# A change to a kernel

A Trainium2 kernel in raw Bass. Each change is traced through the code before it is run; then its result is given, and at the end why.

## The reference

~~~python
import numpy as np
import jax
import jax.numpy as jnp
def _softmax(x, axis=-1):
    return jax.nn.softmax(x, axis=axis)
def _gelu(x):
    return jax.nn.gelu(x, approximate=True)
def _silu(x):
    return jax.nn.silu(x)
def _sigmoid(x):
    return jax.nn.sigmoid(x)
def _layernorm(x, axis=-1, eps=1e-05):
    m = jnp.mean(x, axis=axis, keepdims=True)
    v = jnp.var(x, axis=axis, keepdims=True)
    return (x - m) / jnp.sqrt(v + eps)
def _scatter_add(tgt, idx, src, axis=0):
    return tgt.at[idx].add(src)
def _segment_sum(src, seg, n):
    return jax.ops.segment_sum(src, seg, n)
kernel_name = 'mk_adj_preln_d1_adj_r2_1bcdfb'
def setup_inputs(seed: int=0):
    np.random.seed(seed)
    _w = jnp.asarray
    def _rec_inputs():
        import jax
        import jax.numpy as jnp
        _gk = jax.random.key(seed)
        x = 7.22e-05 + 1 * jax.random.normal(jax.random.fold_in(_gk, 1), (64, 128, 1024), jnp.float32)
        _a = jax.random.bernoulli(jax.random.fold_in(_gk, 2), 0.015625, (128, 128))
        _a = jnp.logical_or(_a, jnp.swapaxes(_a, -1, -2))
        _a = jnp.logical_or(_a, jnp.eye(128, dtype=bool))
        _af = _a.astype(jnp.float32)
        _af = _af * jax.random.uniform(jax.random.fold_in(_gk, 3), (128, 128), jnp.float32, 0.05, 0.27663)
        adj = _af
        return (x, adj)
    x, adj = _rec_inputs()
    def _L0_gnn_setup():
        import jax, jax.numpy as jnp
        import numpy as np
        N, B, T = (1024, 16, 128)
        key = jax.random.key(seed)
        k1, k2, k3, k4 = jax.random.split(key, 4)
        x = jax.random.normal(k1, (B, T, N), dtype=jnp.float32)
        weight = jax.random.normal(k2, (T, T), dtype=jnp.float32) * (1.0 / np.sqrt(T))
        bias = jax.random.normal(k3, (T,), dtype=jnp.float32) * 0.01
        u = jax.random.uniform(k4, (N * N, 2), dtype=jnp.float32, minval=1e-06, maxval=1.0 - 1e-06)
        gumbel = -jnp.log(-jnp.log(u))
        return {'x': x, 'weight': weight, 'bias': bias, 'gumbel': gumbel}
    _L0_gnn_all = _L0_gnn_setup()
    _L0_gnn_in = {k: v for k, v in _L0_gnn_all.items() if k in ('bias', 'gumbel')}
    del _L0_gnn_all
    return {'x': x, 'adj': adj, 'L0_gnn_bias': _L0_gnn_in['bias'], 'L0_gnn_gumbel': _L0_gnn_in['gumbel']}
def reference(x, adj, L0_gnn_bias, L0_gnn_gumbel):
    import jax
    import jax.numpy as jnp
    def _L0_gnn_ref(x, weight, bias, gumbel):
        import jax, jax.numpy as jnp
        import numpy as np
        N, B, T = (1024, 16, 128)
        xp = jnp.transpose(x, (2, 0, 1))
        n = xp.shape[0]
        xs = jax.lax.stop_gradient(xp)
        x_avg = xs.mean(axis=1)
        x_norm = x_avg / jnp.maximum(jnp.linalg.norm(x_avg, axis=-1, keepdims=True), 1e-12)
        sim = (x_norm @ x_norm.T + 1.0) * 0.5
        sim_flat = sim.reshape(-1)
        score0 = sim_flat + gumbel[:, 0]
        score1 = 1.0 - sim_flat + gumbel[:, 1]
        adj = (score0 > score1).astype(xp.dtype).reshape(n, n)
        adj_sym = jnp.clip(adj + adj.T, 0.0, 1.0)
        nmask = jnp.clip(adj_sym + jnp.eye(n, dtype=xp.dtype), 0.0, 1.0)
        common = nmask @ nmask.T
        max_common = common.max()
        valid = adj_sym * (common > 1.0).astype(xp.dtype) > 0
        struct = jnp.where(valid, common / max_common * common, 0.0)
        W = adj * struct
        deg = W.sum(axis=0)
        dinv = jnp.where(deg > 0, deg ** (-0.5), 0.0)
        Wn = dinv[:, None] * W * dinv[None, :]
        xw = jnp.einsum('nbt,to->nbo', xp, weight)
        out = jnp.einsum('sd,sbt->dbt', Wn, xw) + bias
        return jnp.transpose(out, (1, 2, 0))
    h = jnp.maximum(_layernorm(x, axis=-1), 0.0)
    x = x + _L0_gnn_ref(h, adj, L0_gnn_bias, L0_gnn_gumbel)
    return x
_drawn_inputs = setup_inputs
def setup_inputs(seed=0):
    import zlib
    import numpy as np
    out = dict(_drawn_inputs(seed))
    spreads = {}
    factors = {'L0_gnn_bias': 6.086, 'L0_gnn_gumbel': 8.0}
    for name, (base, spread) in spreads.items():
        noise = np.random.default_rng([zlib.crc32(name.encode()), seed]).standard_normal(out[name].shape)
        drawn = base * np.exp(spread * noise) if base else spread * noise
        out[name] = jnp.asarray(drawn.astype(out[name].dtype))
    for name, factor in factors.items():
        out[name] = (out[name] * factor).astype(out[name].dtype)
    return out
~~~

## The kernel

This version passes the check below. Parts that the changes do not touch are left out, as marked.

~~~python
from contextlib import ExitStack
import concourse.bass as bass
from concourse import mybir
def bass_preln_graph_layer(
    nc: bass.Bass,
    x: bass.AP,
    adj: bass.AP,
    bias: bass.AP,
    gumbel: bass.AP,
    out: bass.AP,
):
    fp32 = mybir.dt.float32
    fp16 = mybir.dt.float16
    bf16 = mybir.dt.bfloat16
    int32 = mybir.dt.int32
    ALU = mybir.AluOpType
    ACT = mybir.ActivationFunctionType
    AX = mybir.AxisListType
    B, T, N = x.shape
    P = 128
    NB = N // P
    HALF = 512
    GROUPS = B // 4
    STREAMED = 3
    G_RING = 6
    LN_EPS = 1e-5
    NORM_EPS = 1e-12
    W_TOP = 2.0 ** 9
    H_UP = 2.0 ** 10
    B_UP = 2.0 ** 12
    C_DOWN = 1.0 / 8
    A_ONE = C_DOWN ** 2
    TINY = 1e-18
    EXPONENT = 0x7F800000
    def entry(g, k):
        return g if k == STREAMED else GROUPS + STREAMED * g + k
    PIECES = [(i, 0, N) for i in range(NB - 1)] + [(NB - 1, 0, HALF), (NB - 1, HALF, N)]
    gumbel_block = gumbel.rearrange("(i p j) c -> i p (j c)", p=P, j=N)
    ctx = ExitStack()
    with ctx:
        def sb(name, shape, dt=fp32):
            return ctx.enter_context(nc.sbuf_tensor(name, shape, dt))
        def sem(name):
            return ctx.enter_context(nc.semaphore(name))
# ... lines 45 to 48 left out
        hring = sb("hring", [P, STREAMED, N])
        adj_m = sb("adj_m", [P, NB, N], fp16)
        nm_m = sb("nm_m", [P, NB, N], fp16)
        gout = sb("gout", [P, 4, N])
        rs_row = sb("rs_row", [P, N])
# ... lines 54 to 70 left out
        x_sq = xring[:, 6, :]
        diag_n = xring[:, 7, :]
        xw_uf = xw_u[:, :, :, :].rearrange("p k a n -> p (k a n)").bitcast(fp32)
        a_hi = adj_m
        a_lo = goutf.bitcast(fp16).rearrange("p (a n) -> p a n", n=N)
        h32_first = [xw_uf[:, N:2 * N], xw_uf[:, 2 * N:3 * N], rs_row[:, :]]
        h32_later = [region_a[:, k, :] for k in range(STREAMED)]
        h16 = [hring[:, k, :].bitcast(fp16).rearrange("p (a n) -> p a n", n=N) for k in range(STREAMED)]
        diag_c = gout[:, 1, 0:HALF].bitcast(bf16)
        diag_r = gout[:, 2, :]
        ones_b = gout[:, 3, 0:P // 2].bitcast(bf16)
        w_in = gout[:, 3, 0:P]
        w_t = gout[:, 3, P:2 * P]
        w_s = sb("w_s", [P, P])
        w16 = sb("w16", [P, 2, P], fp16)
        ones16 = sb("ones16", [P, 2], fp16)
        ident = sb("ident", [P, P])
        ident16 = sb("ident16", [P, P], fp16)
        ones = sb("ones", [P, P])
        bias_c = sb("bias_c", [P, 1])
        l1 = sb("l1", [P, 1])
        w_pow = sb("w_pow", [P, 1])
        w_up = sb("w_up", [P, 1])
        w_back = sb("w_back", [P, 1])
        stats = sb("stats", [P, 2, 4, 2, 6])
        mv = sb("mv", [P, 2, 4, 2])
        ve4 = sb("ve4", [P, 2, 4])
        sd = sb("sd", [P, 2, 4])
        y0 = sb("y0", [P, 2, 4])
        nt = sb("nt", [P, 2, 4])
        rstd = sb("rstd", [P, 2, 4])
        nmr = sb("nmr", [P, 2, 4])
        threes = sb("threes", [P, 4])
        zeros = sb("zeros", [P, 4])
        wait_pad = sb("wait_pad", [P, 1])
        col_v = sb("col_v", [P, NB])
        col_s = sb("col_s", [P, NB])
# ... lines 108 to 111 left out
        dinv_up = sb("dinv_up", [P, NB])
        dinv16 = sb("dinv16", [P, NB], fp16)
        s_col = sb("s_col", [P, NB])
        c_col = sb("c_col", [P, NB])
        r_col = sb("r_col", [P, NB])
        psum = ctx.enter_context(nc.psum_tensor("psum", [P, 8 * HALF], fp32))
        big = [psum[:, 0:N], psum[:, N:2 * N]]
        xwp = [psum[:, 2 * N:3 * N], psum[:, 3 * N:4 * N]]
        sum_ps = big[0]
        wt_ps = big[1][:, 0:P]
        ws_ps = big[1][:, HALF:HALF + P]
        norm_ps = big[1][:, 0:NB]
        deg_ps = xwp[0][:, 0:NB]
        s_ps = xwp[0][:, HALF:HALF + NB]
        c_ps = xwp[0]
        r_ps = xwp[0]
        sym_ps = big + xwp
        consts = sem("consts")
        w_loaded = sem("w_loaded")
        bias_loaded = sem("bias_loaded")
        w_turned = sem("w_turned")
        w_scaled = sem("w_scaled")
        w_back_turned = sem("w_back_turned")
        w_ready = sem("w_ready")
        x_loaded = [sem(f"x_loaded{s}") for s in range(16)]
        g_loaded = [sem(f"g_loaded{s}") for s in range(G_RING)]
        dve_step = sem("dve_step")
        pool_step = sem("pool_step")
        stats_made = sem("stats_made")
        mv_made = sem("mv_made")
        ve_made = sem("ve_made")
        sd_made = sem("sd_made")
        y0_made = sem("y0_made")
        rstd_made = sem("rstd_made")
        h_made = sem("h_made")
        h_used = sem("h_used")
        pool_added = sem("pool_added")
        xw_done = sem("xw_done")
        hi_made = sem("hi_made")
        lo_made = sem("lo_made")
        xsum_made = sem("xsum_made")
        sq_made = sem("sq_made")
        norm_done = sem("norm_done")
        normv_made = sem("normv_made")
        norms_made = sem("norms_made")
        diagn_made = sem("diagn_made")
        rnrow_done = sem("rnrow_done")
        xnrm_made = sem("xnrm_made")
        sim_done = sem("sim_done")
        simh_made = sem("simh_made")
        onem_made = sem("onem_made")
        score0_made = sem("score0_made")
        score1_made = sem("score1_made")
        adj_made = sem("adj_made")
        sym_done = sem("sym_done")
        nm_even = sem("nm_even")
        nm_odd = sem("nm_odd")
        common_done = sem("common_done")
# ... lines 170 to 207 left out
        block = ctx.enter_context(nc.Block())
        def cached_xw(g, part):
            at = (g * 2 + part) * N
            return cache[:, bass.ds(at, N)]
        @block.sync
        def _(sp):
            def load_x(slot, g, k):
                sp.dma_start(x1[slot], x[entry(g, k), :, :]).then_inc(x_loaded[slot], 16)
            def load_gumbel(i):
                sp.dma_start(gum[i % G_RING], gumbel_block[i, :, :]).then_inc(g_loaded[i % G_RING], 16)
# ... lines 218 to 246 left out
            def store(g, k):
                sp.wait_ge(out_made, 4 * g + (k + 1))
                sp.dma_start(out[entry(g, k), :, :], gout[:, k, :]).then_inc(out_stored[k], 16)
            with sp.Fori(0, GROUPS // 2 - 1) as it:
                for s in range(8):
                    store(it * 2 + s // 4, s % 4)
                    load_x(s, it * 2 + (s // 4 + 2), s % 4)
            for s in range(8):
                store(GROUPS - 2 + s // 4, s % 4)
            for k in range(4):
                sp.wait_ge(out_stored[k], 16 * GROUPS)
        @block.gpsimd
        def _(pool):
            step = [0]
            def link(ins):
                step[0] += 1
                ins.then_inc(pool_step, 1)
                pool.wait_ge(pool_step, step[0])
            link(nc.gpsimd.memset(ident[:, :], 0.0))
            link(nc.gpsimd.affine_select(out=ident[:, :], in_=ident[:, :], compare_op=ALU.not_equal, fill=1.0,
                                         base=0, pattern=[[-1, P]], channel_multiplier=1))
            nc.gpsimd.tensor_copy(ident16[:, :], ident[:, :]).then_inc(consts, 1)
            link(nc.gpsimd.memset(ones16[:, :], 1.0))
            nc.gpsimd.memset(ones[:, :], 1.0).then_inc(consts, 1)
            link(nc.gpsimd.memset(threes[:, :], 3.0))
            link(nc.gpsimd.memset(zeros[:, :], 0.0))
            nc.gpsimd.memset(pool_sum, 0.0).then_inc(pool_added, 1)
            def newton(q, kk, y_ready, count, signal, base):
                pool.wait_ge(y_ready, count)
                y, v, t, r, m = y0[:, q, 0:kk], ve4[:, q, 0:kk], nt[:, q, 0:kk], rstd[:, q, 0:kk], nmr[:, q, 0:kk]
                nc.gpsimd.tensor_tensor(t, y, y, ALU.mult).then_inc(pool_step, 1)
                pool.wait_ge(pool_step, base + 1)
                nc.gpsimd.tensor_tensor(t, t, v, ALU.mult).then_inc(pool_step, 1)
                pool.wait_ge(pool_step, base + 2)
                nc.gpsimd.tensor_tensor(t, threes[:, 0:kk], t, ALU.subtract).then_inc(pool_step, 1)
                pool.wait_ge(pool_step, base + 3)
                nc.gpsimd.tensor_tensor(r, y, t, ALU.mult).then_inc(pool_step, 1)
                pool.wait_ge(pool_step, base + 4)
                nc.gpsimd.tensor_tensor(m, mv[:, q, 0:kk, 0], r, ALU.mult).then_inc(pool_step, 1)
                pool.wait_ge(pool_step, base + 5)
                nc.gpsimd.tensor_tensor(m, zeros[:, 0:kk], m, ALU.subtract).then_inc(signal, 1)
            base1 = step[0]
            def add(it, u, k):
                pool.wait_ge(h_made, it * 16 + (4 * u + k + 1))
                pool.wait_ge(pool_added, it * 8 + (2 * u + k + 1))
                nc.gpsimd.tensor_tensor(pool_sum, pool_sum, h1[(4 * u + k) % 8], ALU.add).then_inc(pool_added, 1)
            def pass1(it, first):
                for u in range(4):
                    newton(u % 2, 4, y0_made, it * 4 + (u + 1), rstd_made, it * 20 + (base1 + 5 * u))
                    if not (first and u == 0):
                        add(*((it, u - 1) if u else (it - 1, 3)), 1)
                    add(it, u, 0)
            pass1(0, True)
            with pool.Fori(1, GROUPS // 4) as it:
                pass1(it, False)
            add(GROUPS // 4 - 1, 3, 1)
            for i in range(NB):
                pool.wait_ge(onem_made, i + 1)
                pool.wait_ge(g_loaded[i % G_RING], 16 * (i // G_RING + 1))
                if i >= 2:
                    pool.wait_ge(adj_made, i - 1)
                nc.gpsimd.tensor_tensor(score1[i % 2], one_m[i % 2], gum[i % G_RING][:, 1:2 * N:2],
                                        ALU.add).then_inc(score1_made, 1)
            base2 = base1 + 5 * GROUPS
            newton(0, STREAMED, p_y0, 1, p_rstd, base2)
            for i in range(NB - 1):
                pool.wait_ge(ahi_made, i + 1)
                nc.gpsimd.tensor_tensor(a_lo[:, i, :], a_m[:, i, :], a_hi[:, i, :],
                                        ALU.subtract).then_inc(alo_pool, 1)
            pool.wait_ge(deg_done, 1)
            nc.gpsimd.memset(ones_b, 1.0).then_inc(onesb_made, 1)
            pool.wait_ge(rcol_made, 1)
            for j in range(NB):
                last = nc.gpsimd.tensor_tensor(diag_r[:, j * P:(j + 1) * P], ident[:, :],
                                               r_col[:, j:j + 1].to_broadcast([P, P]), ALU.mult)
            last.then_inc(diagr_made, 1)
            for i in range(0, NB, 2):
                pool.wait_ge(bhi_made, i + 1)
                nc.gpsimd.tensor_tensor(b_lo[:, i, :], a_m[:, i, :], b_hi[:, i, :],
                                        ALU.subtract).then_inc(blo_pool, 1)
            with pool.Fori(1, GROUPS) as g:
                newton(0, STREAMED, p_y0, g + 1, p_rstd, g * 5 + base2)
        @block.scalar
        def _(act):
            def normalise(x_tile, h_tile, q, k, signal):
                ins = nc.scalar.activation(h_tile, x_tile, ACT.Relu, bias=nmr[:, q, k:k + 1],
                                           scale=rstd[:, q, k:k + 1])
                if signal is not None:
                    ins.then_inc(signal, 1)
            def root(q, kk, signal):
                nc.scalar.activation(sd[:, q, 0:kk], ve4[:, q, 0:kk], ACT.Sqrt).then_inc(signal, 1)
            def hi_cached(g, u):
                act.wait_ge(xw_done, g + 1)
                nc.scalar.activation(cached_xw(g, 0), xwp[u], ACT.Copy).then_inc(hi_made, 1)
            act.wait_ge(ve_made, 1)
            root(0, 4, sd_made)
            def pass1(it, first, last):
                for u in range(4):
                    g = it * 4 + u
                    act.wait_ge(rstd_made, g + 1)
                    for k in range(4):
                        if not (first and u < 2):
                            if k < 2:
                                act.wait_ge(pool_added, g * 2 + (k - 2))
                            else:
                                act.wait_ge(h_used if k == 2 else xw_done, g * 2 - 3 if k == 2 else g - 1)
                        normalise(x1[4 * u + k], h1[(4 * u + k) % 8], u % 2, k, h_made)
                    if not (last and u == 3):
                        act.wait_ge(ve_made, g + 2)
                        root((u + 1) % 2, 4, sd_made)
                    if not (first and u == 0):
                        hi_cached(g - 1, (u + 1) % 2)
            pass1(0, True, False)
            with act.Fori(1, GROUPS // 4 - 1) as it:
                pass1(it, False, False)
            pass1(GROUPS // 4 - 1, False, True)
            act.wait_ge(xsum_made, 1)
            nc.scalar.activation(x_sq, x_sum, ACT.Square).then_inc(sq_made, 1)
            hi_cached(GROUPS - 1, 1)
            act.wait_ge(normv_made, 1)
            nc.scalar.activation(col_s[:, :], col_v[:, :], ACT.Sqrt).then_inc(norms_made, 1)
            for i in range(NB):
                act.wait_ge(sim_done, i + 1)
                if i >= 2:
                    act.wait_ge(score0_made, i - 1)
                nc.scalar.activation(sim_h[i % 2], big[i % 2], ACT.Copy, scale=0.5, bias=0.5).then_inc(simh_made, 1)
                act.wait_ge(simh_made, i + 1)
                if i >= 2:
                    act.wait_ge(score1_made, i - 1)
                nc.scalar.activation(one_m[i % 2], sim_h[i % 2], ACT.Copy, scale=-1.0, bias=1.0).then_inc(onem_made, 1)
            for i in range(0, NB, 2):
                act.wait_ge(sym_done, i + 1)
                nc.scalar.activation(nm_m[:, i, :], sym_ps[i % 4], ACT.Sign).then_inc(nm_even, 1)
            def normalise_streamed(x_tile, h32, k):
                normalise(x_tile, h32, 0, k, None)
                normalise(x_tile, h16[k][:, 0, :], 0, k, p_h)
            def high_a(p):
                i, c0, c1 = PIECES[p]
                act.wait_ge(a_made, p + 1)
                nc.scalar.activation(a_hi[:, i, c0:c1], a_m[:, i, c0:c1], ACT.Copy).then_inc(ahi_made, 1)
            for p, (i, c0, c1) in enumerate(PIECES):
                act.wait_ge(common_done, p + 1)
                nc.scalar.activation(a_m[:, i, c0:c1], big[i % 2][:, c0:c1], ACT.Square,
                                     scale=C_DOWN).then_inc(sq_common, 1)
# ... lines 391 to 393 left out
                if i == 0:
                    act.wait_ge(p_ve, 1)
                    root(0, STREAMED, p_sd)
                if i >= 1:
                    high_a(i - 1)
                    k = (i - 1) // 2
                    if i == 1:
                        act.wait_ge(p_rstd, 1)
                    if i % 2 == 1 and k < STREAMED:
                        normalise(x1[k], h32_first[k], 0, k, None)
                    elif k < STREAMED:
                        normalise(x1[k], h16[k][:, 0, :], 0, k, p_h)
            high_a(len(PIECES) - 1)
            def hi_streamed(n, k, src=xwp[1]):
                act.wait_ge(p_xw, n + 1)
                nc.scalar.activation(xw_u[:, k, 0, :], src, ACT.Copy, scale=1.0 / H_UP).then_inc(p_hi, 1)
            hi_streamed(0, 0)
            act.wait_ge(degv_made, 1)
            nc.scalar.activation(col_s[:, :], col_v[:, :], ACT.Sqrt).then_inc(degs_made, 1)
            hi_streamed(1, 1, big[0])
            for i in range(NB):
                act.wait_ge(b_made, i + 1)
                nc.scalar.activation(b_hi[:, i, :], a_m[:, i, :], ACT.Copy).then_inc(bhi_made, 1)
            hi_streamed(2, 2)
            act.wait_ge(rrow_done, 1)
            nc.scalar.activation(rs_row[:, :], r_ps, ACT.Copy).then_inc(rrow_made, 1)
            def pass2(it, us):
                for u in us:
                    g = it * 2 + u
                    act.wait_ge(p_ve, g + 2)
                    root(0, STREAMED, p_sd)
                    act.wait_ge(p_rstd, g + 2)
                    for k in range(STREAMED):
                        act.wait_ge(p_xw, g * 3 + (k + 1))
                        normalise_streamed(x1[4 * ((u + 1) % 2) + k], h32_later[k], k)
                    for k in range(STREAMED):
                        act.wait_ge(main_done, g * 4 + (k + 1))
                        hi_streamed(g * 3 + (k + 3), k)
            with act.Fori(0, GROUPS // 2 - 1) as it:
                pass2(it, (0, 1))
            pass2(GROUPS // 2 - 1, (0,))
        @block.vector
        def _(dve):
            step = [0]
            def link(ins):
                step[0] += 1
                ins.then_inc(dve_step, 1)
                dve.wait_ge(dve_step, step[0])
            def moments(x_tile, q, k, signal):
                nc.vector.bn_stats(stats[:, q, k, 0, :], x_tile[:, 0:HALF])
                nc.vector.bn_stats(stats[:, q, k, 1, :], x_tile[:, HALF:N]).then_inc(signal, 1)
            def variance(q, kk, up, stats_sem, n_stats, mv_sem, n_mv, ve_sem):
                dve.wait_ge(stats_sem, n_stats)
                nc.vector.memset(wait_pad[:, :], 0.0)
                for k in range(kk):
                    last = nc.vector.bn_aggr(mv[:, q, k, :], stats[:, q, k, :, :])
                last.then_inc(mv_sem, 1)
                dve.wait_ge(mv_sem, n_mv)
                nc.vector.tensor_scalar(ve4[:, q, 0:kk], mv[:, q, 0:kk, 1], LN_EPS, 4.0 / up ** 2, ALU.add,
                                        ALU.mult).then_inc(ve_sem, 1)
            def lo_cached(g, u):
                dve.wait_ge(hi_made, g + 1)
                nc.vector.tensor_tensor(cached_xw(g, 1), xwp[u], cached_xw(g, 0), ALU.subtract).then_inc(lo_made, 1)
            def tile_moments(it, u, k):
                dve.wait_ge(x_loaded[4 * u + k], it * 16 + 16)
                moments(x1[4 * u + k], u % 2, k, stats_made)
            for k in range(4):
                tile_moments(0, 0, k)
            variance(0, 4, 1.0, stats_made, 4, mv_made, 1, ve_made)
            dve.wait_ge(w_turned, 1)
            link(nc.vector.tensor_reduce(l1[:, :], wt_ps, AX.X, ALU.add, apply_absolute_value=True))
            link(nc.vector.tensor_scalar(l1[:, :], l1[:, :], 1e-30, None, ALU.max))
            link(nc.vector.tensor_scalar(w_pow[:, :].bitcast(int32), l1[:, :].bitcast(int32), EXPONENT, None,
                                         ALU.bitwise_and))
            link(nc.vector.reciprocal(w_up[:, :], w_pow[:, :]))
            link(nc.vector.tensor_scalar(w_up[:, :], w_up[:, :], W_TOP, None, ALU.mult))
            link(nc.vector.tensor_scalar(w_back[:, :], w_pow[:, :], 1.0 / W_TOP, None, ALU.mult))
            nc.vector.tensor_scalar(w_t, wt_ps, w_up[:, 0:1], None, ALU.mult).then_inc(w_scaled, 1)
            dve.wait_ge(w_back_turned, 1)
            link(nc.vector.tensor_copy(w_s[:, :], ws_ps))
            link(nc.vector.tensor_copy(w16[:, 0, :], w_s[:, :]))
            nc.vector.tensor_tensor(w16[:, 1, :], w_s[:, :], w16[:, 0, :], ALU.subtract).then_inc(w_ready, 1)
            def pass1(it, first, last):
                for u in range(4):
                    g = it * 4 + u
                    more = not (last and u == 3)
                    nxt = (it, u + 1) if u < 3 else (it + 1, 0)
                    if more:
                        tile_moments(*nxt, 0)
                    dve.wait_ge(sd_made, g + 1)
                    nc.vector.reciprocal(y0[:, u % 2, :], sd[:, u % 2, :]).then_inc(y0_made, 1)
                    if more:
                        for k in range(1, 4):
                            tile_moments(*nxt, k)
                    if not (first and u < 2):
                        lo_cached(g - 2, u % 2)
                    if more:
                        variance((u + 1) % 2, 4, 1.0, stats_made, g * 4 + 8, mv_made, g + 2, ve_made)
            pass1(0, True, False)
            with dve.Fori(1, GROUPS // 4 - 1) as it:
                pass1(it, False, False)
            pass1(GROUPS // 4 - 1, False, True)
            dve.wait_ge(h_used, 2 * GROUPS)
            dve.wait_ge(pool_added, 2 * GROUPS + 1)
            nc.vector.tensor_tensor(x_sum, sum_ps, pool_sum, ALU.add).then_inc(xsum_made, 1)
            def refine(v, y):
                link(nc.vector.tensor_tensor(col_t[:, :], y, y, ALU.mult))
                link(nc.vector.tensor_tensor(col_t[:, :], col_t[:, :], v, ALU.mult))
                link(nc.vector.tensor_scalar(col_t[:, :], col_t[:, :], -0.5, 1.5, ALU.mult, ALU.add))
                link(nc.vector.tensor_tensor(y, y, col_t[:, :], ALU.mult))
            dve.wait_ge(norm_done, 1)
            nc.vector.tensor_copy(col_v[:, :], norm_ps).then_inc(normv_made, 1)
            dve.wait_ge(norms_made, 1)
            link(nc.vector.tensor_scalar(col_y[:, :], col_s[:, :], TINY, None, ALU.max))
            link(nc.vector.reciprocal(rnorm[:, :], col_y[:, :]))
            dve.wait_ge(normv_made, 1)
            refine(col_v[:, :], rnorm[:, :])
            link(nc.vector.tensor_scalar(rnorm[:, :], rnorm[:, :], 1.0 / (B * NORM_EPS), None, ALU.min))
            for j in range(NB):
                last = nc.vector.tensor_scalar(diag_n[:, j * P:(j + 1) * P], ident[:, :], rnorm[:, j:j + 1], None,
                                               ALU.mult)
            last.then_inc(diagn_made, 1)
            lo_cached(GROUPS - 2, 0)
            lo_cached(GROUPS - 1, 1)
            dve.wait_ge(rnrow_done, 1)
            dve.wait_ge(xsum_made, 1)
            nc.vector.tensor_tensor(x_nrm, x_sum, big[1], ALU.mult).then_inc(xnrm_made, 1)
            def make_score0(i):
                dve.wait_ge(simh_made, i + 1)
                dve.wait_ge(g_loaded[i % G_RING], 16 * (i // G_RING + 1))
                if i >= 2:
                    dve.wait_ge(adj_made, i - 1)
                nc.vector.tensor_tensor(score0[i % 2], sim_h[i % 2], gum[i % G_RING][:, 0:2 * N:2],
                                        ALU.add).then_inc(score0_made, 1)
# ... lines 528 to 538 left out
            def streamed_moments(q, nth, k, signal):
                dve.wait_ge(x_loaded[4 * q + k], nth * 16 + (LOADS1 + 16))
                moments(x1[4 * q + k], 0, k, signal)
# ... lines 542 to 544 left out
            def low_h(n, h32, k):
                dve.wait_ge(p_h, n + 1)
                nc.vector.tensor_tensor(h16[k][:, 1, :], h32, h16[k][:, 0, :], ALU.subtract).then_inc(p_hlo, 1)
            def low_a(p):
                i, c0, c1 = PIECES[p]
                dve.wait_ge(ahi_made, p + 1)
                nc.vector.tensor_tensor(a_lo[:, i, c0:c1], a_m[:, i, c0:c1], a_hi[:, i, c0:c1],
                                        ALU.subtract).then_inc(alo_dve, 1)
            for p, (i, c0, c1) in enumerate(PIECES):
                dve.wait_ge(sq_common, p + 1)
# ... lines 555 to 575 left out
            nc.vector.scalar_tensor_tensor(out=dinv[:, :], in0=col_v[:, :], scalar=0.0, in1=dinv[:, :],
                                           op0=ALU.is_gt, op1=ALU.mult).then_inc(dinv_made, 1)
            def lo_streamed(n, k, src=xwp[1]):
                dve.wait_ge(p_hi, n + 1)
                nc.vector.scalar_tensor_tensor(out=xw_u[:, k, 1, :], in0=src, scalar=1.0 / H_UP,
                                               in1=xw_u[:, k, 0, :], op0=ALU.mult, op1=ALU.subtract).then_inc(p_lo, 1)
            dve.wait_ge(dinv_made, 1)
            nc.vector.tensor_copy(dinv16[:, :], dinv[:, :]).then_inc(dinv16_made, 1)
            link(nc.vector.tensor_scalar(dinv_up[:, :], dinv[:, :], B_UP, None, ALU.mult))
            lo_streamed(0, 0)
            def prepare(u, nth, g):
                for k in range(STREAMED):
                    streamed_moments((u + 1) % 2, nth, k, p_stats)
                variance(0, STREAMED, H_UP, p_stats, g * 3 + 6, p_mv, g + 2, p_ve)
# ... lines 590 to 606 left out
            for i in range(1, NB, 2):
                dve.wait_ge(bhi_made, i + 1)
                nc.vector.tensor_tensor(b_lo[:, i, :], a_m[:, i, :], b_hi[:, i, :],
                                        ALU.subtract).then_inc(blo_dve, 1)
            prepare(0, 0, 0)
            lo_streamed(2, 2)
            dve.wait_ge(bias_loaded, 16)
            dve.wait_ge(rrow_made, 1)
            def finish(it, s, first):
                g, k = it * 2 + s // 4, s % 4
                dve.wait_ge(main_done, g * 4 + (k + 1))
                if not (first and s < 4):
                    dve.wait_ge(out_stored[k], g * 16)
                nc.vector.scalar_tensor_tensor(out=gout[:, k, :], in0=big[k % 2], scalar=w_back[:, 0:1],
                                               in1=rs_row[:, :], op0=ALU.mult, op1=ALU.mult).then_inc(scaled, 1)
                dve.wait_ge(x_loaded[s], it * 16 + (LOADS1 + 16))
                dve.wait_ge(scaled, g * 4 + (k + 1))
                nc.vector.scalar_tensor_tensor(out=gout[:, k, :], in0=gout[:, k, :], scalar=bias_c[:, 0:1],
                                               in1=x1[s], op0=ALU.add, op1=ALU.add).then_inc(out_made, 1)
            def pass2(it, first, last):
                for u in range(2):
                    g = it * 2 + u
                    more = not (last and u == 1)
                    if more:
                        if not (first and u == 0):
                            prepare(u, it if u == 0 else it + 1, g)
                        dve.wait_ge(p_sd, g + 2)
                        nc.vector.reciprocal(y0[:, 0, 0:STREAMED], sd[:, 0, 0:STREAMED]).then_inc(p_y0, 1)
                    for k in range(4):
                        finish(it, 4 * u + k, first)
                        if more and k == 0:
                            for kk in range(STREAMED):
                                low_h(g * 3 + (kk + 3), h32_later[kk], kk)
                        if more and k >= 1:
                            lo_streamed(g * 3 + (k + 2), k - 1)
            pass2(0, True, False)
            with dve.Fori(1, GROUPS // 2 - 1) as it:
                pass2(it, False, False)
            pass2(GROUPS // 2 - 1, False, True)
        @block.tensor
        def _(pe):
            pe.wait_ge(consts, 2)
            pe.wait_ge(w_loaded, 16)
            nc.tensor.transpose(wt_ps, w_in, ident[:, :]).then_inc(w_turned, 1)
            pe.wait_ge(w_scaled, 1)
            nc.tensor.transpose(ws_ps, w_t, ident[:, :]).then_inc(w_back_turned, 1)
            pe.wait_ge(w_ready, 1)
            def make_xw(dst, h_tile, signal):
                for j in range(NB):
                    mm = nc.tensor.matmul(dst[:, j * P:(j + 1) * P], h_tile[:, j * P:(j + 1) * P], w_s[:, :],
                                          start=True, stop=True)
                mm.then_inc(signal, 1)
            def pass1(it, first, last):
                for u in range(4):
                    g = it * 4 + u
                    for k in (2, 3):
                        h_tile = h1[(4 * u + k) % 8]
                        pe.wait_ge(h_made, g * 4 + (k + 1))
                        for c in range(0, N, HALF):
                            mm = nc.tensor.matmul(sum_ps[:, c:c + HALF], ident[:, :], h_tile[:, c:c + HALF],
                                                  start=(first and u == 0 and k == 2),
                                                  stop=(last and u == 3 and k == 3), skip_group_check=True)
                        mm.then_inc(h_used, 1)
                    if not (first and u < 2):
                        pe.wait_ge(lo_made, g - 1)
                    make_xw(xwp[u % 2], h_tile, xw_done)
            pass1(0, True, False)
            with pe.Fori(1, GROUPS // 4 - 1) as it:
                pass1(it, False, False)
            pass1(GROUPS // 4 - 1, False, True)
            def spread(dst, diag, ready, signal):
                pe.wait_ge(ready, 1)
                for j in range(NB):
                    mm = nc.tensor.matmul(dst[:, j * P:(j + 1) * P], ones[:, :], diag[:, j * P:(j + 1) * P],
                                          start=True, stop=True)
                mm.then_inc(signal, 1)
            pe.wait_ge(sq_made, 1)
            for j in range(NB):
                mm = nc.tensor.matmul(norm_ps[:, j:j + 1], x_sq[:, j * P:(j + 1) * P], ones[:, 0:1],
                                      start=True, stop=True)
            mm.then_inc(norm_done, 1)
            spread(big[1], diag_n, diagn_made, rnrow_done)
            pe.wait_ge(xnrm_made, 1)
            for i in range(NB):
                if i >= 2:
                    pe.wait_ge(simh_made, i - 1)
                for c in range(0, N, HALF):
                    mm = nc.tensor.matmul(big[i % 2][:, c:c + HALF], x_nrm[:, i * P:(i + 1) * P],
                                          x_nrm[:, c:c + HALF], start=True, stop=True)
                mm.then_inc(sim_done, 1)
            pe.wait_ge(adj_made, NB)
            pe.wait_ge(simh_made, NB)
            pe.wait_ge(lo_made, GROUPS)
            for i in range(NB):
                if i >= 4:
                    pe.wait_ge(nm_odd if i % 2 else nm_even, i // 2 - 1)
                dst = sym_ps[i % 4]
                for c in range(0, N, HALF):
                    nc.tensor.matmul(dst[:, c:c + HALF], ident16[:, :], adj_m[:, i, c:c + HALF],
                                     start=True, stop=False, skip_group_check=True)
                for j in range(NB):
                    nc.tensor.matmul(dst[:, j * P:(j + 1) * P], adj_m[:, j, i * P:(i + 1) * P], ident16[:, :],
                                     start=False, stop=False, skip_group_check=True)
                nc.tensor.matmul(dst[:, i * P:(i + 1) * P], ident16[:, :], ident16[:, :],
                                 start=False, stop=True, skip_group_check=True).then_inc(sym_done, 1)
            def degree(p):
                i, c0, c1 = PIECES[p]
                pe.wait_ge(alo_pool if i < NB - 1 else alo_dve, i + 1 if i < NB - 1 else p - (NB - 2))
                for part in (a_hi, a_lo):
                    for j in range(c0 // P, c1 // P):
                        mm = nc.tensor.matmul(deg_ps[:, j:j + 1], part[:, i, j * P:(j + 1) * P], ones16[:, 0:1],
                                              start=(i == 0 and j == 0 and part is a_hi),
                                              stop=(i == NB - 1 and part is a_lo), skip_group_check=True)
                return mm
            pe.wait_ge(nm_even, 3)
            for i, c0, c1 in PIECES:
                if i >= 2:
                    pe.wait_ge(sq_common, i - 1)
                for kb in range(NB):
                    if i == 0:
                        pe.wait_ge(nm_odd if kb % 2 else nm_even, kb // 2 + 1)
                    for c in range(c0, c1, HALF):
                        mm = nc.tensor.matmul(big[i % 2][:, c:c + HALF], nm_m[:, kb, i * P:(i + 1) * P],
                                              nm_m[:, kb, c:c + HALF], start=(kb == 0), stop=(kb == NB - 1))
                mm.then_inc(common_done, 1)
                if i >= 3 and c0 == 0:
                    degree(i - 3)
            def xw_streamed(n, k, n_out, dst=xwp[1]):
                pe.wait_ge(p_hlo, n + 1)
                if n_out is not None:
                    pe.wait_ge(p_lo, n_out)
                pairs = ((0, 0), (0, 1), (1, 0))
                for j in range(NB):
                    for a, b in pairs:
                        mm = nc.tensor.matmul(dst[:, j * P:(j + 1) * P], h16[k][:, a, j * P:(j + 1) * P],
                                              w16[:, b, :], start=((a, b) == pairs[0]), stop=((a, b) == pairs[-1]))
                mm.then_inc(p_xw, 1)
            degree(NB - 3)
            xw_streamed(0, 0, None)
# ... lines 746 to 751 left out
            for j in range(NB):
                for i in range(NB):
                    mm = nc.tensor.matmul(s_ps[:, j:j + 1], a_hi[:, i, j * P:(j + 1) * P], dinv16[:, i:i + 1],
                                          start=(i == 0), stop=(i == NB - 1))
            mm.then_inc(s_done, 1)
            pe.wait_ge(onesb_made, 1)
            for j in range(NB):
                pe.wait_ge(diagc_made, j + 1)
                mm = nc.tensor.matmul(c_ps[:, j * P:(j + 1) * P], ones_b, diag_c[:, j * P:(j + 1) * P],
                                      start=True, stop=True)
            mm.then_inc(crow_done, 1)
            xw_streamed(2, 2, 1)
            pe.wait_ge(p_lo, 2)
# ... lines 765 to 774 left out
            for k in (0, 1):
                for j in range(NB):
                    if k == 0:
                        pe.wait_ge(blo_dve if j % 2 else blo_pool, j // 2 + 1)
                    for c in range(0, N, HALF):
                        mm = nc.tensor.matmul(big[k][:, c:c + HALF], xw_u[:, k, 0, j * P:(j + 1) * P],
                                              b_lo[:, j, c:c + HALF], start=False, stop=(j == NB - 1))
                mm.then_inc(main_done, 1)
            def node_product(k, hi, lo):
                dst = big[k % 2]
                for j in range(NB):
                    for xw, parts in ((hi, (b_hi, b_lo)), (lo, (b_hi,))):
                        for part in parts:
                            for c in range(0, N, HALF):
                                mm = nc.tensor.matmul(dst[:, c:c + HALF], xw[:, j * P:(j + 1) * P],
                                                      part[:, j, c:c + HALF],
                                                      start=(j == 0 and xw is hi and part is b_hi),
                                                      stop=(j == NB - 1 and xw is lo))
                mm.then_inc(main_done, 1)
            def pass2(it, first, last):
                for u in range(2):
                    g = it * 2 + u
# ... lines 797 to 810 left out
_INS = ['x', 'adj', 'L0_gnn_bias', 'L0_gnn_gumbel']
_OUTS = [((64, 128, 1024), 'float32')]
def kernel(**inputs):
# ... lines 814 to 819 left out
    for name in _INS:
        a = _np.ascontiguousarray(inputs[name])
        arrays[f"in_{name}_dram"] = a
        args.append(nc.dram_tensor(f"in_{name}_dram", a.shape, _mybir.dt.from_np(a.dtype), kind="ExternalInput").ap())
    for i, (shape, dtype) in enumerate(_OUTS):
        dt = _mybir.dt.from_np(_np.dtype(dtype))
        args.append(nc.dram_tensor(f"out_{i}_dram", shape, dt, kind="ExternalOutput").ap())
# ... lines 827 to 831 left out
~~~

## The check

Each version is built for the chip and then run in the instruction-level simulator with its race detector on. The run must end, and the outputs must be finite and agree with the reference within bounds. A version can fail by a data race, a semaphore race, a deadlock, NaN or inf, wrong values, a read of memory that it has not written, or a refusal by the build. The simulator fills memory that was never written with NaN and refuses most reads of bytes that still belong to an earlier tile.

## Change 1, to the kernel above

~~~diff
--- before.py
+++ after.py
@@ -86,6 +86,7 @@
         ones16 = sb("ones16", [P, 2], fp16)
         ident = sb("ident", [P, P])
         ident16 = sb("ident16", [P, P], fp16)
+        minus16 = sb("minus16", [P, P], fp16)
         ones = sb("ones", [P, P])
         bias_c = sb("bias_c", [P, 1])
         l1 = sb("l1", [P, 1])
@@ -148,7 +149,9 @@
         pool_added = sem("pool_added")
         xw_done = sem("xw_done")
         hi_made = sem("hi_made")
-        lo_made = sem("lo_made")
+        hi_taken = sem("hi_taken")
+        lo_dve = sem("lo_dve")
+        lo_act = sem("lo_act")
         xsum_made = sem("xsum_made")
         sq_made = sem("sq_made")
         norm_done = sem("norm_done")
@@ -267,6 +270,9 @@
                                          base=0, pattern=[[-1, P]], channel_multiplier=1))
             nc.gpsimd.tensor_copy(ident16[:, :], ident[:, :]).then_inc(consts, 1)
             link(nc.gpsimd.memset(ones16[:, :], 1.0))
+            link(nc.gpsimd.memset(minus16[:, :], 0.0))
+            link(nc.gpsimd.affine_select(out=minus16[:, :], in_=minus16[:, :], compare_op=ALU.not_equal, fill=-1.0,
+                                         base=0, pattern=[[-1, P]], channel_multiplier=1))
             nc.gpsimd.memset(ones[:, :], 1.0).then_inc(consts, 1)
             link(nc.gpsimd.memset(threes[:, :], 3.0))
             link(nc.gpsimd.memset(zeros[:, :], 0.0))
@@ -338,6 +344,8 @@
             def hi_cached(g, u):
                 act.wait_ge(xw_done, g + 1)
                 nc.scalar.activation(cached_xw(g, 0), xwp[u], ACT.Copy).then_inc(hi_made, 1)
+            def lo_odd(g):
+                nc.scalar.activation(cached_xw(g, 1), xwp[1], ACT.Copy).then_inc(lo_act, 1)
             act.wait_ge(ve_made, 1)
             root(0, 4, sd_made)
             def pass1(it, first, last):
@@ -350,10 +358,13 @@
                                 act.wait_ge(pool_added, g * 2 + (k - 2))
                             else:
                                 act.wait_ge(h_used if k == 2 else xw_done, g * 2 - 3 if k == 2 else g - 1)
+                        if k == 2 and not (last and u == 3):
+                            act.wait_ge(ve_made, g + 2)
+                            root((u + 1) % 2, 4, sd_made)
+                        if k == 2 and u % 2 == 1 and not (first and u == 1):
+                            act.wait_ge(hi_taken, it * 2 + (u - 1) // 2)
+                            lo_odd(g - 2)
                         normalise(x1[4 * u + k], h1[(4 * u + k) % 8], u % 2, k, h_made)
-                    if not (last and u == 3):
-                        act.wait_ge(ve_made, g + 2)
-                        root((u + 1) % 2, 4, sd_made)
                     if not (first and u == 0):
                         hi_cached(g - 1, (u + 1) % 2)
             pass1(0, True, False)
@@ -453,7 +464,7 @@
                                         ALU.mult).then_inc(ve_sem, 1)
             def lo_cached(g, u):
                 dve.wait_ge(hi_made, g + 1)
-                nc.vector.tensor_tensor(cached_xw(g, 1), xwp[u], cached_xw(g, 0), ALU.subtract).then_inc(lo_made, 1)
+                nc.vector.tensor_tensor(cached_xw(g, 1), xwp[u], cached_xw(g, 0), ALU.subtract).then_inc(lo_dve, 1)
             def tile_moments(it, u, k):
                 dve.wait_ge(x_loaded[4 * u + k], it * 16 + 16)
                 moments(x1[4 * u + k], u % 2, k, stats_made)
@@ -485,8 +496,8 @@
                     if more:
                         for k in range(1, 4):
                             tile_moments(*nxt, k)
-                    if not (first and u < 2):
-                        lo_cached(g - 2, u % 2)
+                    if u % 2 == 0 and not (first and u == 0):
+                        lo_cached(g - 2, 0)
                     if more:
                         variance((u + 1) % 2, 4, 1.0, stats_made, g * 4 + 8, mv_made, g + 2, ve_made)
             pass1(0, True, False)
@@ -668,8 +679,15 @@
                                                   stop=(last and u == 3 and k == 3), skip_group_check=True)
                         mm.then_inc(h_used, 1)
                     if not (first and u < 2):
-                        pe.wait_ge(lo_made, g - 1)
+                        pe.wait_ge(lo_act if u % 2 else lo_dve, it * 2 + u // 2)
                     make_xw(xwp[u % 2], h_tile, xw_done)
+                    if u % 2 == 0 and not (first and u == 0):
+                        pe.wait_ge(hi_made, g)
+                        for c in range(0, N, HALF):
+                            mm = nc.tensor.matmul(xwp[1][:, c:c + HALF], minus16[:, :],
+                                                  cached_xw(g - 1, 0)[:, c:c + HALF],
+                                                  start=False, stop=True, skip_group_check=True)
+                        mm.then_inc(hi_taken, 1)
             pass1(0, True, False)
             with pe.Fori(1, GROUPS // 4 - 1) as it:
                 pass1(it, False, False)
@@ -696,7 +714,7 @@
                 mm.then_inc(sim_done, 1)
             pe.wait_ge(adj_made, NB)
             pe.wait_ge(simh_made, NB)
-            pe.wait_ge(lo_made, GROUPS)
+            pe.wait_ge(lo_dve, GROUPS // 2 + 1)
             for i in range(NB):
                 if i >= 4:
                     pe.wait_ge(nm_odd if i % 2 else nm_even, i // 2 - 1)
~~~

### Trace

1. Hunks in order.
 - A new SBUF tile `minus16` [128,128] fp16, 256 bytes per partition.
 - `lo_made` is replaced by `hi_taken`, `lo_dve` and `lo_act`.
 - Pool fills `minus16` by a memset and an `affine_select`, both linked.
 - ACT gains `lo_odd`, which copies `xwp[1]` to `cached_xw(g, 1)`.
 - In ACT `pass1`, the root moves before the k == 2 normalise, and `lo_odd(g - 2)` is added for odd u.
 - DVE `lo_cached` signals `lo_dve`; in `pass1` it runs for even u only.
 - PE waits on `lo_act` or `lo_dve`, then after `make_xw` at even u adds two matmuls of `minus16` with hi into `xwp[1]` and signals `hi_taken`.
 - The PE wait before the symmetry loop becomes `lo_dve >= GROUPS // 2 + 1`.

2. Pool fill. The memset writes 0, and `affine_select` with `not_equal` keeps 0 off the diagonal and fills -1.0 on it. Each `link` waits for its own increment, and `base1 = step[0]` is read afterwards, so Newton's and ACT's `rstd_made` bases shift together in Python. `memset(ones...)` is issued after both waits and raises `consts` to 2; PE begins with `pe.wait_ge(consts, 2)`. So `minus16` is complete before PE reads it. Space: growth is 256 bytes, and the total cannot be formed because several tiles are left out.

3. Semaphore counts, with GROUPS = 16.
 - The subtraction runs at even g = 2, 4, ..., 14, so `hi_taken` reaches 7.
 - `lo_odd` at g = 3 waits for 0*2+1 = 1 and stores group 1. At g = 5 it waits for 2 and stores group 3. At g = 15 it waits for 7 and stores group 13. Each matches the subtraction at g - 1.
 - PE at g = 3 waits `lo_act >= 1`, at g = 5 `lo_act >= 2`, at g = 15 `lo_act >= 7`. These agree.
 - DVE `lo_cached` in `pass1` handles groups 0, 2, ..., 12, which is 7 increments. PE at g = 2 waits for 1 and at g = 14 for 7. The tail `lo_cached(GROUPS - 2, 0)` and `lo_cached(GROUPS - 1, 1)` make 9 = 16//2+1.
 - Group 15 is never subtracted on PE, so the DVE tail for it is the correct form.

4. Could there be a cycle? PE at g = 2 waits `hi_made >= 2`, made by `hi_cached(1, 1)` at the end of ACT's u = 2. ACT gets there through `ve_made >= 4`, `h_used >= 1`, `xw_done >= 1` and `xw_done >= 2`. `ve_made` 4 comes from DVE's u = 2, which needs `sd_made >= 3` (ACT's root at u = 1) and `hi_made >= 1` (ACT's end of u = 1). None needs PE past `make_xw` of g = 1. ACT at g = 3 then waits `hi_taken >= 1` before its k = 2 normalise, and PE's subtraction at g = 2 needs nothing later from ACT. The moved root at g = 5 waits `ve_made >= 7`; DVE's u = 1 there has no lo step and needs `sd_made >= 6`, issued at ACT's g = 4. No cycle shows.

5. Conflicts over `xwp[1]`. PE's subtraction waits `hi_made >= g`, whose increment is on the ACT read of that PSUM region, so the read has finished. ACT's `lo_odd` waits on `hi_taken`, carried by the second matmul; the Trainium skill's TensorE page says matmuls complete in program order, so both halves have landed. The next `make_xw(xwp[1])` waits on `lo_act`. DVE reads only `xwp[0]` during `pass1`, which lies in other banks. The lo values of group 13 are observed by PE at g = 15. No unordered pair is found.

6. Operands. `minus16` is a [128,128] fp16 stationary operand; the moving operand is 512 columns of the cache, which ACT has already written as hi. Each output is one 2 KiB bank. The contraction gives `minus16.T @ hi = -hi`, which is the intended sign. The cache's dtype is on a left-out line. `skip_group_check=True` is set.

7. Does `start=False` add to the product? The data in `xwp[1]` was written by `make_xw`, whose loop is `for j in range(NB)` with `start=True, stop=True` on `dst[:, j * P:(j + 1) * P]`. Each bank of 512 fp32 therefore receives four separate starts, of 128 columns each. The Trainium skill's PSUM page states that a starting matmul clears the written-bits of the whole 2 KiB bank over the quadrants it writes, leaves the data, and sets bits only for its own columns.
 By hand for bank 0 of `xwp[1]`: j = 0 sets columns 0–127; j = 1 clears the bank and sets 128–255; j = 2 clears and sets 256–383; j = 3 clears and sets 384–511. At the end only 384–511 are set. In the second bank only the j = 7 block is set.

8. Follow the subtraction. The matmul over `c:c + HALF` has no start. Where the bit is set (blocks 3 and 7) it adds, giving xw - hi. Where the bit is clear (blocks 0, 1, 2, 4, 5, 6) it overwrites, giving -hi. The passing code relies on this same rule in `degree`: start is given only for `i == 0 and j == 0 and part is a_hi`, and the other columns of `deg_ps`, written earlier by `make_xw` and the symmetry matmuls, must find cleared bits. So bank-wide clearing is in force in the simulator as well. Nothing between `make_xw` and the subtraction sets the bits again: `make_xw(xwp[0])` and the sums use other banks.

9. Effect. `lo_odd` stores -hi as the low part for six of eight node blocks in odd groups 1 to 13. `node_product` forms hi·b_hi + hi·b_lo + lo·b_hi, so for these blocks hi·b_hi cancels and only hi·b_lo remains. Entries `entry(g, STREAMED)` = 1, 3, ..., 13 lose about three quarters of their graph term. Hidden `pass2` lines presumably feed these cached parts into `node_product`; the two-part cache has no other evident use. The inputs are positive after Relu and the adjacency weights are positive, so the lost term is a sizeable fraction of unity, far above rounding. All values stay finite.

10. Weighing. Counts, ordering and fill close. The written-bits fault is certain on every schedule and raises no error, so the run should end and the comparison should fail. A refusal for space or an unseen dtype is possible but unsupported by printed lines. Forecast: finite but wrong values.

Verdict before the run: it gives wrong values (chance of passing: 4 in 100).

### Result

The version gave wrong values.

~~~text
output 0 (64, 128, 1024): relative error 8.514e-02 (under 2e-2 is asked for); farthest at (9, 85, 359): 1.9092779159545898 for 2.545807361602783
~~~

## Trying a fix

Steps 7 to 9 found this fault: `make_xw` starts at every `j`. Index 9 in (9, 85, 359) is `entry(9, STREAMED)`, an odd group whose low part `lo_odd` stores; 1.909 stands for 2.546. Each bank needs one start, at its first block, so every column's bit survives.

~~~diff
--- before.py
+++ after.py
@@ -666,5 +666,5 @@
                 for j in range(NB):
                     mm = nc.tensor.matmul(dst[:, j * P:(j + 1) * P], h_tile[:, j * P:(j + 1) * P], w_s[:, :],
-                                          start=True, stop=True)
+                                          start=(j * P % HALF == 0), stop=True, skip_group_check=True)
                 mm.then_inc(signal, 1)
             def pass1(it, first, last):
~~~

The start at j = 0 or 4 clears its bank; the next three blocks find clear bits, overwrite and set them. All 512 columns per bank then accept the subtraction as an addition. Later users of these banks start afresh, including `degree`. The remaining risks are the simulator's treatment of a continued bank after `stop=True`, and the cache dtype on a left-out line. Semaphore counts and space do not change. Chance of passing: 88 in 100.

The patched version passed the check.

The pass bears out the cause, and adding after `stop=True` raised no complaint in the simulator; the patched version was not run on a chip. The patch cures the fault: the bits of all eight blocks survive until the subtraction. It adds no wait and keeps ACT's low parts for the odd groups. It gives up only the group check on `make_xw`'s matmuls, which the subtraction already skipped. No other printed line needs the same mend.

## Why change 1 failed

The deciding rule is the one on the Trainium skill's PSUM page: a start clears the written-bits of the whole 2 KiB bank over the quadrants written, and keeps the data. In the first kernel the repeated starts were harmless, since each block was complete in one matmul and DVE did the subtraction. The page measured this clearing on trn2, so a chip would give wrong numbers without an error.

The trace in hindsight. The forecast was right. Step 7 decided it, by running the four starts of a bank, and step 8 drew the consequence for the subtraction. Step 2 has one false detail: "Newton's and ACT's `rstd_made` bases shift together". ACT waits on `rstd_made` with `g + 1` and no base; `base1` shifts only Pool's `pool_step` counts. The runs settle step 6's doubt about the unseen cache dtype as far as the build and this check go, and step 9's guess that the cached parts are used in `pass2` is supported by the wrong entry and by the pass of the patched version. Step 9 also calls the values after Relu and the adjacency weights positive. Both can be zero and are only non-negative, which still keeps the lost terms from cancelling one another. "About three quarters" in step 9 was not measured. The counts in steps 3 and 4 recompute as stated.

To carry over. When a `start=False` matmul is added onto a PSUM tile, replay every earlier matmul in that 2 KiB bank and quadrant: columns written before the last `start=True`, and not written by it or since, have lost their written-bits and will be overwritten, not added to.
